# A change to a kernel

A Trainium2 kernel in raw Bass. Each change is traced through the code before it is run; then its result is given, and at the end why.

## The inputs

The reference program's inputs, by name, type and shape:

~~~text
L0_attn_hidden_states: float32 [8, 256, 128]
L0_attn_Wq: float32 [128, 128]
L0_attn_Wk: float32 [128, 128]
L0_attn_Wv: float32 [128, 128]
L0_attn_Wb: float32 [4, 128]
L0_attn_qconv_w: float32 [128, 4]
L0_attn_kconv_w: float32 [128, 4]
L0_attn_vconv_w: float32 [128, 4]
L0_attn_fir_short_w: float32 [4, 32, 3]
L0_attn_fir_long_w: float32 [4, 32, 63]
L0_attn_gate_w1: float32 [256, 160]
L0_attn_gate_b1: float32 [256]
L0_attn_gate_w2: float32 [16, 256]
L0_attn_log_temp: float32 [4]
L0_attn_base_bias: float32 [4, 4]
L0_attn_floor_raw: float32 [4, 4]
L0_attn_onorm_w: float32 [32]
L0_attn_Wo: float32 [128, 128]
L0_ffn_Wg: float32 [128, 8]
L0_ffn_W11: float32 [8, 128, 256]
L0_ffn_W12: float32 [8, 128, 256]
L0_ffn_W2: float32 [8, 256, 128]
~~~

## The kernel

This version passes the check below. Parts that the changes do not touch are left out, as marked.

~~~python
from contextlib import ExitStack
import concourse.bass as bass
from concourse import mybir
F32 = mybir.dt.float32
F32R = mybir.dt.float32r
ALU = mybir.AluOpType
ACT = mybir.ActivationFunctionType
AX = mybir.AxisListType
P = 128
B, L, D = 8, 256, 128
H, DH = 4, 32
C = 32
NPAIR = B // 2
TOK = 2 * L
NT = TOK // P
M = TOK // C
# ... lines 17 to 22 left out
E, FF = 8, 256
FC = FF // P
# ... lines 25 to 28 left out
def gv(*halves):
    return [(what, i) for i in halves for what in ("gate", "sig", "value", "fuse")]
def y(e):
    return [("y", e), ("add", e)]
def dgv(i):
    return [(what, i) for what in ("dgate", "dsig", "dvalue")]
START = [("t16t", 0), ("conv", 0), ("mix0", 1), ("t16", 0), ("y_out", 0), *dgv(10), ("mix1", 1), ("dfuse", 10),
         ("k_silu", 0), ("conv", 1), *dgv(11), ("mix2", 1), ("mix_sq", 1), ("dy", 4), ("dfuse", 11), ("scale0", 1),
         ("t32", 0), ("t32_add", 0), ("vb", 0), ("moved", 0), ("dadd", 4), *dgv(12), ("w", 0), ("w_out", 0),
         ("k_hc", 0), ("dy", 5), ("dfuse", 12), ("scale1", 1), ("conv", 2), *dgv(13), ("dadd", 5), ("out", 1),
         ("dfuse", 13)]
SCAN = [[("ln_cen", 1), ("ln_sq", 1), ("dy", 6), *dgv(14), ("dadd", 6), ("ln_var", 1), ("conv", 3)],
        [("dfuse", 14), *dgv(15), ("ln_out", 1), ("dfuse", 15)], [("x2t", 1), ("dy", 7), ("dadd", 7)],
        [("q_silu", 0), ("q_hc", 0), ("qk_sq", 0), ("norms", 0)],
        [("router", 1), ("beta", 0), ("tanh", 0), ("beta_hc", 0), ("dstore", 0)],
        [("gate", 0), ("sig", 0), ("value", 0), ("fuse", 0)],
        [("gate", 1), ("sig", 1), ("value", 1), ("fuse", 1), ("norm", 0), ("gate", 2)],
        [("sig", 2), ("value", 2), ("gate", 3), ("fuse", 2)], [("g", 0), ("weigh", 0)], [("g", 1), ("mask", 0)],
        [("sig", 3), ("value", 3), ("fuse", 3), ("centre", 0), ("square", 0)],
        [("y", 0), ("add", 0), ("centre", 3), ("spread", 0)], [("gate", 4), ("sig", 4), ("value", 4), ("fuse", 4)],
        [("gate", 5), ("square", 3), ("sig", 5), ("value", 5), ("spread", 3)], [("fuse", 5)],
        [("gate", 6), ("centre", 1), ("sig", 6), ("value", 6), ("square", 1)]]
TAIL = [("delta", 0), ("fuse", 6), ("centre", 2), ("spread", 1), ("square", 2), ("y", 1), ("gate", 7), ("sig", 7),
        ("value", 7), ("hidden_x", 0), ("spread", 2), ("fuse", 7), ("stats", 0), ("gate", 8), ("sig", 8),
        ("gelu_set", 0), ("hidden_s", 0), ("add", 1), ("value", 8), ("y", 2), ("gelu", 0), ("exp_set", 0), ("fuse", 8),
        ("logits", 0), ("add", 2), ("y", 3), ("gate", 9), ("exp_in", 0), ("exp", 0), ("sig", 9), ("value", 9),
        ("softmax", 0), ("fuse", 9), ("add", 3)]
rest = [("fir", channel) for channel in range(FIR_FIRST, DH)]
for items in SCAN[:-1]:
    if rest and not any(what == "g" for what, _ in items):
        items.append(rest.pop(0))
assert not rest
# ... lines 61 to 74 stand in the diff
    ctx = ExitStack()
    with ctx:
        def sb(name, *shape):
            return ctx.enter_context(nc.sbuf_tensor(name, [P, *shape], F32))
        def sem(name):
            return ctx.enter_context(nc.semaphore(name))
        def parts(room, *widths):
            at = 0
            for w in widths:
                yield room[:, at:at + w]
                at += w
        x_sb = sb("x_sb", 2 * B, D)
        xnp = sb("xnp", B, KS + L)
        v_hc = sb("v_hc", B, 2 + NC, DH)
# ... lines 89 to 94 left out
        late_sb = sb("late_sb", 3 * D + 2 * HID + 2 + 2 * H * NP + E + 2 * NP + 2)
        (wq_sb, wk_sb, wo_sb, w1x, w1s, b1_sb, w2r, wg_sb, bias_hc, floor_hc, logt, on_sb) = parts(
            late_sb, D, D, D, HID, HID, 2, 2 * H * NP, E, NP, NP, 1, 1)
# ... lines 98 to 102 left out
        w11_sb, w12_sb = sb("w11_sb", E, FF), sb("w12_sb", E, FF)
        w11_lo, w12_lo = sb("w11_lo", E, FF), sb("w12_lo", E, FF)
        w2_sb = sb("w2_sb", E * FC, D)
        temp, table_out = sb("temp", 4), sb("table_out", 2 * NPAIR)
# ... lines 107 to 112 left out
        before, after = sb("before", E, E), sb("after", E, E)
# ... lines 114 to 135 left out
        psq = sb("psq", NP, M, DH)
        pcen = toep_room[:, 0:NP * TOK].rearrange("p (a m d) -> p a m d", a=NP, m=M)
        xn = psq[:, :, :, :].rearrange("p a m d -> p (a m d)").rearrange("p (j d) -> p j d", d=D)
        xsq = w2_sb
        pmean, pvar = sb("pmean", NP, M), sb("pvar", NP, M)
        stats, stats_t = sb("stats", M, C), sb("stats_t", M, C)
        hm = sb("hm", 2, TOK)
        lg = sb("lg", M, C)
        lb = sb("lb", M, NP)
        g0, gm, g1, pr = sb("g0", M), sb("gm", M), sb("g1", M), sb("pr", M, NP)
        oh = sb("oh", M, DH)
        o_t = sb("o_t", TOK)
        x1_two = [sb(f"x1_{k}", NT, D) for k in range(2)]
        cen2 = sb("cen2", NT, D)
        sq2 = psq[:, NP - 1, :, :].rearrange("p m d -> p (m d)").rearrange("p (j d) -> p j d", d=D)
        st2 = sb("st2", 4, NT)
        x2t, x2_hi, x2_lo = sb("x2t", TOK), sb("x2_hi", TOK), sb("x2_lo", TOK)
        rs, rt, ru = sb("rs", NT, E), sb("rt", NT, E), sb("ru", NT, E)
        cmp, cmq = (lg[:, M // 2 * k:M // 2 * k + M // 2, :].rearrange("p m t -> p (m t)").rearrange(
            "p (j e f) -> p j e f", e=E, f=E) for k in range(2))
        sg = toep_room[:, NP * TOK:(NP + 2) * TOK].rearrange("p (k n) -> p k n", k=2)
        raw = v_room[:, 0:E * FF].rearrange("p (e f) -> p e f", e=E)
        fu = v_room[:, 0:4 * TOK].rearrange("p (k f n) -> p k f n", k=2, f=FC)
        ps = [ctx.enter_context(nc.psum_tensor(f"ps{i}", [P, 512], F32)) for i in range(8)]
        GATE, VALUE, YB = (5, 0), (6, 1), 7
        FIR = (2, 3, 5, 6)
        a_d = nc.dram_tensor("a_d", [M, P, C], F32).ap()
        t_d = nc.dram_tensor("t_d", [M, P, C], F32).ap()
        names = """early_loaded late_loaded expert_loaded x_first_loaded x_rest_loaded zeros_ready consts_ready pool_consts
        toep_loaded t_zeroed w_scaled
        xn_ready xt_done xt_copied v_proj v_silu v_ready short_first short_ready ln_cen ln_sq ln_ms ln_rs
        fir_done long_ready temp_act temp_vec stats_zero
        q_done k_done beta_done q_silu k_silu b_tanh bt_ready qk_ready qk_squared ms_ready rn_ready beta_ready kq_ready
        kb_ready nbm_ready g_done a_ready attn_ready at_ready aoff_ready a_stored a_items t_items t_stored t16_loaded
        moved vb_ready t16t_ready y_done y_ready t32_done t32_ready w_done w_ready u_done s_done o_done
        p_copied delta_ready cen_ready psq_ready stats_ready hmid_done hm_ready lg_done ex_in ex_out mix_ready
        osq_ready om_ready orn_ready mix_vec ot_ready wo_done x1_ready
        b_cen b_sq b_ms b_rs xn2_ready x2t_done x2t_ready x2_split w_split raw_loaded r_done r_in r_ex gate_done val_done sg_ready fu_ready
        y2_done acc_done out_stored v_vec a1_vec a2_vec b_vec a1_pool a1_dve""".split()
# ... lines 175 to 177 left out
        def freed(eng, name, value):
            if value > 0:
                eng.wait_ge(s[name], value)
# ... lines 181 to 190 left out
        def pipeline(body):
            for b in range(-1, NPAIR):
                of = [pair if 0 <= pair < NPAIR else None for pair in (b + 2, b + 1, b, b - 1)]
# ... lines 194 to 199 left out
        PARTS = (slice(0, NT), slice(NT, 2 * B))
        @block.sync
        def _(sp):
            sp.dma_start(x_sb[:, 0:NT, :], x_d[:, 0:NT, :]).then_inc(s["x_first_loaded"], 16)
# ... lines 204 to 206 left out
            sp.dma_start(x_sb[:, NT:2 * B, :], x_d[:, NT:2 * B, :]).then_inc(s["x_rest_loaded"], 16)
# ... lines 208 to 210 left out
            def first(u):
# ... lines 212 to 227 left out
                freed(sp, "y_done", u)
                freed(sp, "t16t_ready", u)
# ... lines 230 to 232 left out
            sp.wait_ge(s["v_ready"], NPAIR)
            sp.wait_ge(s["short_ready"], NPAIR)
            sp.dma_start(raw, w11.rearrange("e d f -> d e f")).then_inc(s["raw_loaded"], 16)
            for u in range(1, NPAIR):
                first(u)
        @block.gpsimd
        def _(pool):
# ... lines 240 to 269 left out
            link(pool.affine_select(out=before[:], in_=before[:], compare_op=ALU.is_gt, fill=0.0, base=0,
                                    pattern=[[1, E], [-1, E]], channel_multiplier=0))
            link(pool.affine_select(out=after[:], in_=after[:], compare_op=ALU.is_gt, fill=0.0, base=0,
                                    pattern=[[-1, E], [1, E]], channel_multiplier=0))
            link(pool.affine_select(out=id16[:], in_=id16[:], compare_op=ALU.is_equal, fill=0.0, base=0,
                                    pattern=[[1, HB], [-1, HB]], channel_multiplier=0))
            pool.memset(stats[:], 0.0).then_inc(s["consts_ready"], 1)
# ... lines 277 to 281 left out
            def first(u):
# ... lines 283 to 287 left out
                freed(pool, "y_done", u)
# ... lines 289 to 293 left out
                freed(pool, "t_stored", u * 32)
# ... lines 295 to 309 left out
            def body(u, t, b, c):
                if b is not None and t is not None:
                    mix_norm(b)
                if b is not None:
                    pool.wait_ge(s["b_ms"], b + 1)
                    pool.tensor_tensor(st2[:, 2, :], st2[:, 1, :], mh[:, 0:NT], ALU.pow).then_inc(s["b_rs"], 1)
                if u is not None:
                    norms(u)
                    first(u)
                if u is None and t is not None:
                    mix_norm(t)
            norms(0)
            first(0)
            pipeline(body)
        def two_banks(p, i):
            return p >= 2 or 4 <= i < (10, E * FC)[p]
        def bank_of(p, i):
            return i % 2 if two_banks(p, i) else 0
        def units_before(p, i):
            same = [p * E * FC + i - j for j in range(1, p * E * FC + i + 1)]
# ... lines 330 to 336 stand in the diff
            def heads(bank, col, n, lhs, rhs, **kw):
                for h in range(H):
                    q = slice(C * h, C * h + C)
                    ins = pe.matmul(bank[q, col:col + n], lhs(q), rhs(q), skip_group_check=True, **kw)
                return ins
            def chunks(ms, bank, n, lhs, rhs):
                for m in ms:
                    ins = heads(bank(m), n * m % 512, n, lambda q: lhs(q, m), lambda q: rhs(q, m),
                                start=True, stop=True)
                return ins
            def held():
                pe.wait_ge(s["pool_consts"], PADS_READY)
            pe.wait_ge(s["pool_consts"], ONES_READY)
            for _ in range(WARM):
                pe.matmul(ps[7][:, 0:P], ones[:], ones[:], start=True, stop=True)
            pe.wait_ge(s["pool_consts"], PADS_READY)
            def turn(i):
                pe.wait_ge(s["xn_ready"], min(i, 1) + 1)
                for j in range(NT):
                    ins = pe.transpose(ps[i][:, P * j:P * j + P], xn[:, NT * i + j, :], ident[:, :])
# ... lines 357 to 364 left out
            def conv(u, part):
                if part == 0:
                    pe.wait_ge(s["w_scaled"], 8)
                    freed(pe, "attn_ready", u)
                    if u == NPAIR - 1:
# ... lines 370 to 407 left out
            for i in range(1, NPAIR):
# ... lines 409 to 414 left out
            pe.wait_ge(s["v_ready"], NPAIR)
# ... lines 416 to 424 left out
            def body(u, t, b, c):
                u1 = None if u is None else u + 1
                (t1, t_16) = (None, None) if t is None else (t + 1, t * 16 + 16)
                def gate(i, p=b):
                    if p is None:
                        return
                    if i == 0:
                        pe.wait_ge(s["w_split"], 4)
                        pe.wait_ge(s["x2_split"], p * 2 + 2)
                    elif u is not None and two_banks(p, i) and not two_banks(p, i - 1):
                        pe.wait_ge(s["attn_ready"], u + 1)
                    freed(pe, "sg_ready", units_before(p, i))
                    expert_product(ps[GATE[bank_of(p, i)]], w11_sb, w11_lo, i).then_inc(s["gate_done"], 1)
                def value(i, p=b):
                    if p is None:
                        return
                    freed(pe, "fu_ready", units_before(p, i))
                    expert_product(ps[VALUE[bank_of(p, i)]], w12_sb, w12_lo, i).then_inc(s["val_done"], 1)
                def down(e, p=b):
                    if p is None:
# ... lines 445 to 457 stand in the diff
                                            w2_sb[:, FC * e + f, :], start=(f == 0), stop=(f == FC - 1))
                    ins.then_inc(s["y2_done"], 1)
                def later(step):
                    return lambda i: step(i, c)
                def g_half(half):
                    if u is not None:
                        scores(u1, half)
                def fir(c):
                    if b is None:
                        long_filter(c)
                def hidden_x(_):
                    if t is not None:
                        pe.wait_ge(s["delta_ready"], t + 1)
                        for k in range(2):
                            pe.matmul(ps[2 + k][:, :], w1x[:, P * k:P * k + P], xnp[:, bass.ds(t * 2, 2), KS:KS + L],
                                      start=True, stop=False)
                def hidden_s(_):
                    if t is not None:
                        pe.wait_ge(s["stats_ready"], t + 1)
                        for k in range(2):
                            pe.matmul(ps[2 + k][:, :], w1s[:, P * k:P * k + P],
                                      stats_t[:, :, :].rearrange("p m t -> p (m t)"),
                                      start=False, stop=True).then_inc(s["hmid_done"], 1)
                def logits(_):
                    if t is not None:
                        pe.wait_ge(s["hm_ready"], t * 2 + 2)
                        for k in range(2):
                            ins = pe.matmul(ps[4][:, :], w2e[:, k, :, :].rearrange("p h j -> p (h j)"), hm[:, k, :],
                                            start=(k == 0), stop=(k == 1))
                        ins.then_inc(s["lg_done"], 1)
# ... lines 488 to 494 stand in the diff
                                            start=True, stop=True)
                        ins.then_inc(s["wo_done"], 1)
                def project_qk(part):
                    if u is not None:
                        conv(u, part)
                def beta_out(_):
                    if u is not None:
                        project_beta(u)
                def t16_off(_):
                    if t is not None:
                        held()
                        freed(pe, "ex_in", t)
                        pe.wait_ge(s["aoff_ready"], t1)
# ... lines 508 to 511 left out
                    if t is not None:
                        held()
                        pe.wait_ge(s["y_ready"], t1)
                        pe.wait_ge(s["t16t_ready"], t1)
                        chunks(range(M), lambda m: ps[2], 32, lambda q, m: y_sb[q, m, :],
                               lambda q, m: t16_t[q, m, :]).then_inc(s["t32_done"], 1)
                def w(_):
                    if t is not None:
                        held()
                        pe.wait_ge(s["t32_ready"], t1)
                        pe.wait_ge(s["kb_ready"], t1)
                        chunks(range(M), lambda m: ps[3], 32, lambda q, m: kb[q, m, :],
                               lambda q, m: t32_t[q, m, :]).then_inc(s["w_done"], 1)
                def x2t_turn(_):
# ... lines 526 to 532 stand in the diff
                def router(_):
# ... lines 534 to 540 stand in the diff
                        ins.then_inc(s["r_done"], 1)
                steps = {"gate": gate, "value": value, "y": down, "g": g_half, "fir": fir, "hidden_x": hidden_x,
                         "hidden_s": hidden_s, "logits": logits, "out": output, "conv": project_qk, "beta": beta_out,
                         "t16": t16_off, "t32": t32, "w": w, "x2t": x2t_turn, "router": router,
                         "dgate": later(gate), "dvalue": later(value), "dy": later(down)}
                def run(items):
                    for what, i in items:
                        if what in steps:
                            steps[what](i)
# ... lines 550 to 555 stand in the diff
                        if n == 0:
                            pe.wait_ge(s["w_ready"], t1)
                            pe.wait_ge(s["vb_ready"], t1)
                            pe.wait_ge(s["moved"], t1)
                        else:
                            pe.wait_ge(s_ready[n - 1], t1)
                        for k in range(2):
                            m = k * NC + n
                            ins = heads(ps[4], DH * k, DH, lambda q: t32_t[q, m, :], lambda q: vb[q, m, :],
                                        start=True, stop=(n == 0))
                            if n:
# ... lines 567 to 573 stand in the diff
                        if n < NC - 1:
                            for k in range(2):
                                m = k * NC + n
                                ins = heads(ps[3], DH * k, DH, lambda q: kn[q, m, :], lambda q: u_sb[q, k, :],
                                            start=(n == 0 and k == 0), stop=(n == NC - 2))
                            ins.then_inc(s["s_done"], 1)
                        for k in range(2):
                            m = k * NC + n
                            if n:
                                heads(ps[2], DH * m, DH, lambda q: q_t[q, m, :], lambda q: s_sb[q, k, :],
                                      start=True, stop=False)
# ... lines 585 to 591 stand in the diff
        def _(act):
            half = "p (b l) -> p b l"
            def turn(i):
                act.wait_ge(s["xt_done"], i + 1)
                act.activation(xnp[:, 2 * i:2 * i + 2, KS:KS + L], ps[i][:, :].rearrange(half, b=2),
                               ACT.Copy).then_inc(s["xt_copied"], 1)
            act.wait_ge(s["pool_consts"], PADS_READY)
            for g in range(2):
                act.wait_ge(s["ln_cen"], g + 1)
                act.activation(xsq[:, PARTS[g], :], xn[:, PARTS[g], :], ACT.Square).then_inc(s["ln_sq"], 1)
                if g == 0:
                    turn(0)
            def project_v(i):
                act.wait_ge(s["v_proj"], i + 1)
# ... lines 606 to 633 left out
            for i in range(1, NPAIR):
                turn(i)
            for i in range(1, NPAIR):
# ... lines 637 to 640 left out
            act.activation(temp[:, 2:3], temp[:, 1:2], ACT.Exp, scale=-1.0).then_inc(s["temp_act"], 1)
# ... lines 642 to 650 left out
            def body(u, t, b, c):
                def gate(i, p=b):
                    if p is None:
                        return
                    act.wait_ge(s["gate_done"], p * E * FC + i + 1)
                    freed(act, "fu_ready", p * E * FC + i - 1)
# ... lines 657 to 664 left out
                def delta(_):
# ... lines 666 to 669 left out
                def square(p):
# ... lines 671 to 673 left out
                def hidden(_):
                    if t is not None:
                        for k in range(2):
                            act.wait_ge(s["hmid_done"], t * 2 + k + 1)
                            act.activation(hm[:, k, :], ps[2 + k][:, :], ACT.Gelu,
                                           bias=b1_sb[:, k:k + 1]).then_inc(s["hm_ready"], 1)
# ... lines 680 to 684 left out
                def exp_in(_):
                    if t is not None:
                        act.wait_ge(s["ex_in"], t + 1)
                        act.activation(pr[:, :, :], lb[:, :, :], ACT.Exp, scale=temp[:, 1:2]).then_inc(s["ex_out"], 1)
                def mix_sq(last):
# ... lines 690 to 708 left out
                def w_out(_):
                    if t is not None:
                        act.wait_ge(s["w_done"], t + 1)
                        act.activation(wneg_t[:, :, :], ps[3][:, :].rearrange(bank, m=M), ACT.Copy,
                                       scale=-1.0).then_inc(s["w_ready"], 1)
                def ln_sq(_):
                    if b is not None:
                        act.wait_ge(s["b_cen"], b + 1)
                        act.activation(sq2[:, :, :], cen2[:, :, :], ACT.Square).then_inc(s["b_sq"], 1)
                def x2t_out(_):
                    if b is not None:
                        act.wait_ge(s["x2t_done"], b + 1)
                        act.activation(x2t[:, :], ps[YB][:, :], ACT.Copy).then_inc(s["x2t_ready"], 1)
                def router(_):
                    if b is not None:
                        act.wait_ge(s["r_in"], b + 1)
                        act.activation(rt[:, :, :], rs[:, :, :], ACT.Exp).then_inc(s["r_ex"], 1)
                steps = {"reload": reload, "sig": gate, "fir": fir, "delta": delta, "square": square, "gelu": hidden, "exp": exp_in, "gelu_set": table(0, ACT.Gelu), "exp_set": table(1, ACT.Exp),
                         "mix_sq": mix_sq, "moved": moved, "k_silu": beside(k_silu), "q_silu": beside(q_silu),
                         "qk_sq": beside(qk_squares), "tanh": tanh, "y_out": y_out, "w_out": w_out, "ln_sq": ln_sq,
                         "x2t": x2t_out, "router": router, "dsig": lambda i: gate(i, c),
                         "dstore": lambda _: store(c)}
                def run(items):
                    for what, i in items:
                        if what in steps:
                            steps[what](i)
                def store(p):
                    if p is not None:
                        act.wait_ge(s["acc_done"], p * E + E)
                        act.dma_start(out_d[:, bass.ds(p * NT, NT), :], x1_two[p % 2][:, :, :]).then_inc(s["out_stored"], 16)
                if t is None:
# ... lines 740 to 745 stand in the diff
                        if n:
# ... lines 747 to 760 stand in the diff
        @block.vector
        def _(dve):
            def flat(a):
                return a.rearrange("p m c -> p (m c)")
            def scaled(dst, src, k):
                for j in range(4):
                    dve.tensor_tensor(dst[:, j, :], src, taps[:, k, j, :], ALU.mult).then_inc(s["w_scaled"], 1)
            norm = chained(dve, "v_vec", 0, 4 + 2 * NPAIR)
            def centre(g):
                part = PARTS[g]
                xt = x_sb[:, part, :]
                dve.wait_ge(s[("x_first_loaded", "x_rest_loaded")[g]], 16)
                norm(dve.tensor_reduce(st[:, 0, part], xt, AX.X, ALU.add))
                dve.scalar_tensor_tensor(xn[:, part, :], st[:, 0, part].unsqueeze(2).to_broadcast([P, part.stop - part.start, D]),
                                         -1.0 / D, xt, ALU.mult, ALU.add).then_inc(s["ln_cen"], 1)
            def variance(g):
                v = st[:, 1, PARTS[g]]
                dve.wait_ge(s["ln_sq"], g + 1)
# ... lines 779 to 786 left out
            centre(0)
# ... lines 788 to 794 left out
            centre(1)
# ... lines 796 to 820 left out
            def to_beta(u, chain):
                dve.wait_ge(s["b_tanh"], u + 1)
                freed(dve, "vb_ready", u)
                chain(dve.transpose(flat(beta[:, :, :]), flat(tb[:, :, :])))
                dve.tensor_scalar(beta[:, :, :], beta[:, :, :], 0.5, 0.5, ALU.mult, ALU.add).then_inc(s["beta_ready"], 1)
            def normalise(u, chain):
                dve.wait_ge(s["rn_ready"], u * 2 + 1)
                freed(dve, "moved", u)
# ... lines 829 to 836 left out
                freed(dve, "w_done", u)
# ... lines 838 to 900 left out
            step(dve.reciprocal(temp[:, 1:2], temp[:, 0:1]))
            step(dve.tensor_scalar(floor_hc, floor_hc, 0.05, None, ALU.mult))
            step(dve.tensor_copy(w2e[:, :, :, 0:NP], w2r.rearrange("p (k h j) -> p k h j", k=2, h=H)))
            step(dve.tensor_tensor(wo_sb, wo_sb, on_sb.to_broadcast([P, D]), ALU.mult))
            step.end()
            def body(u, t, b, c):
                if u is not None:
                    first = chained(dve, "a1_vec", u, A1_VEC)
                if t is not None:
                    chain = chained(dve, "a2_vec", t, A2_VEC)
                if b is not None:
                    chain_b = chained(dve, "b_vec", b, B_VEC)
                chain_m = {last: chained(dve, "mix_vec", pair, MIX_VEC)
                           for last in (0, 1) if (pair := mixed(t, b, last)) is not None}
                def weigh(_):
                    if b is None:
                        return
                    dve.wait_ge(s["r_ex"], b + 1)
                    chain_b(dve.tensor_reduce(st2[:, 3, :], rt[:, :, :], AX.X, ALU.add))
                    chain_b(dve.reciprocal(st2[:, 3, :], st2[:, 3, :]))
                    chain_b(dve.tensor_tensor(rt[:, :, :], rt[:, :, :], st2[:, 3, :].unsqueeze(2).to_broadcast([P, NT, E]),
                                              ALU.mult))
                    for j in range(NT):
                        of = rt[:, j:j + 1, :].to_broadcast([P, E, E])
                        oe = rt[:, j, :].unsqueeze(2).to_broadcast([P, E, E])
                        dve.tensor_tensor(cmp[:, j, :, :], of, oe, ALU.is_ge)
                        ins = dve.tensor_tensor(cmq[:, j, :, :], of, oe, ALU.is_gt)
                    chain_b(ins)
                    fl = "p j e f -> p j (e f)"
                    bc = [P, NT, E * E]
                    chain_b(dve.tensor_tensor(cmp[:, :, :, :].rearrange(fl), cmp[:, :, :, :].rearrange(fl),
                                              before[:, :, :].rearrange("p e f -> p (e f)").unsqueeze(1).to_broadcast(bc),
                                              ALU.mult))
                    chain_b(dve.tensor_tensor(cmq[:, :, :, :].rearrange(fl), cmq[:, :, :, :].rearrange(fl),
# ... lines 935 to 937 left out
                    chain_b(dve.tensor_reduce(ru[:, :, :], cmp[:, :, :, :], AX.X, ALU.add))
                    chain_b(dve.scalar_tensor_tensor(rs[:, :, :], ru[:, :, :], 1.5, rt[:, :, :], ALU.is_lt, ALU.mult))
                    chain_b(dve.tensor_reduce(st2[:, 3, :], rs[:, :, :], AX.X, ALU.add))
                    chain_b(dve.tensor_scalar(st2[:, 3, :], st2[:, 3, :], 1e-8, None, ALU.add))
                    chain_b(dve.reciprocal(st2[:, 3, :], st2[:, 3, :]))
                    chain_b(dve.tensor_tensor(rs[:, :, :], rs[:, :, :], st2[:, 3, :].unsqueeze(2).to_broadcast([P, NT, E]),
                                              ALU.mult))
                    chain_b.end()
                def value(i, p=b):
                    if p is None:
                        return
                    e, f = i // FC, i % FC
                    dve.wait_ge(s["sg_ready"], p * E * FC + i + 1)
                    dve.wait_ge(s["val_done"], p * E * FC + i + 1)
                    freed(dve, "y2_done", p * E + e - 1)
                    dve.tensor_tensor(fu[:, e % 2, f, :], sg[:, i % 2, :], ps[VALUE[bank_of(p, i)]][:, :],
                                      ALU.mult).then_inc(s["fu_ready"], 1)
                def down(e, p=b):
                    if p is None:
                        return
                    x1 = x1_two[p % 2]
                    dve.wait_ge(s["y2_done"], p * E + e + 1)
                    freed(dve, "acc_done", p * E + e)
                    for j in range(NT):
                        ins = dve.scalar_tensor_tensor(x1[:, j, :], ps[out_bank(p, e)][:, P * j:P * j + P], rs[:, j, e:e + 1],
                                                       x1[:, j, :], ALU.mult, ALU.add)
                    ins.then_inc(s["acc_done"], 1)
                def norm(_):
                    if u is not None:
                        normalise(u, first)
                def masked(_):
                    if u is not None:
                        masks(u, first)
                def path(p, pair):
                    if p == 2:
                        return delta_hc[:, :, :].rearrange("p (b n) d -> p b n d", b=2)
                    if p == 3:
                        return v_hc[:, bass.ds(pair * 2, 2), 2:2 + NC, :]
# ... lines 976 to 978 left out
                def centre(p):
# ... lines 980 to 989 left out
                    dve.tensor_scalar(stats[:, :, 2 * p], pmean[:, p, :], 1.0 / DH, None, ALU.mult)
                def spread(p):
# ... lines 992 to 995 left out
                    chain(dve.tensor_scalar(stats[:, :, 2 * p + 1], pvar[:, p, :], 1.0 / DH, None, ALU.mult))
                def stats_out(_):
                    if t is not None:
                        dve.transpose(flat(stats_t[:, :, :]), flat(stats[:, :, :])).then_inc(s["stats_ready"], 1)
                def exp_in(_):
# ... lines 1001 to 1007 left out
                    dve.tensor_tensor(lb[:, :, :], lb[:, :, :], g0[:, :].unsqueeze(2).to_broadcast([P, M, NP]),
                                      ALU.subtract).then_inc(s["ex_in"], 1)
                def softmax(_):
# ... lines 1011 to 1053 left out
                def output(_):
                    if b is not None:
                        dve.wait_ge(s["wo_done"], b + 1)
                        freed(dve, "out_stored", b * 16 - 16)
                        dve.tensor_tensor(x1_two[b % 2][:, :, :], ps[YB][:, :].rearrange("p (j d) -> p j d", j=NT),
                                          x_sb[:, bass.ds(b * NT, NT), :], ALU.add).then_inc(s["x1_ready"], 1)
# ... lines 1060 to 1080 left out
                def ln_cen(_):
                    if b is not None:
                        dve.wait_ge(s["x1_ready"], b + 1)
                        x1 = x1_two[b % 2]
                        chain_b(dve.tensor_reduce(st2[:, 0, :], x1[:, :, :], AX.X, ALU.add))
                        dve.scalar_tensor_tensor(cen2[:, :, :], st2[:, 0, :].unsqueeze(2).to_broadcast([P, NT, D]), -1.0 / D,
                                                 x1[:, :, :], ALU.mult, ALU.add).then_inc(s["b_cen"], 1)
                def ln_var(_):
# ... lines 1089 to 1092 left out
                def ln_out(_):
                    if b is not None:
                        dve.wait_ge(s["b_rs"], b + 1)
                        dve.tensor_tensor(cen2[:, :, :], cen2[:, :, :], st2[:, 2, :].unsqueeze(2).to_broadcast([P, NT, D]),
                                          ALU.mult).then_inc(s["xn2_ready"], 1)
                def x2_parts(_):
                    if b is not None:
                        dve.wait_ge(s["x2t_ready"], b + 1)
                        freed(dve, "val_done", b * E * FC)
                        dve.tensor_copy(x2_hi[:, :].bitcast(F32R), x2t[:, :]).then_inc(s["x2_split"], 1)
                        dve.wait_ge(s["x2_split"], b * 2 + 1)
                        dve.tensor_tensor(x2_lo[:, :].bitcast(F32R), x2t[:, :], x2_hi[:, :],
                                          ALU.subtract).then_inc(s["x2_split"], 1)
                def router(_):
                    if b is not None:
                        dve.wait_ge(s["r_done"], b + 1)
                        chain_b(dve.tensor_reduce(st2[:, 3, :], ps[YB][:, 0:NT * E].rearrange("p (j e) -> p j e", e=E),
                                                  AX.X, ALU.max))
                        dve.tensor_tensor(rs[:, :, :], ps[YB][:, 0:NT * E].rearrange("p (j e) -> p j e", e=E),
                                          st2[:, 3, :].unsqueeze(2).to_broadcast([P, NT, E]),
                                          ALU.subtract).then_inc(s["r_in"], 1)
                def parts_of(k):
                    if b is None:
                        high, low = ((w11_sb, w11_lo), (w12_sb, w12_lo))[k]
                        dve.wait_ge(s["raw_loaded"], 16 * k + 16)
                        dve.tensor_copy(high[:, :, :].bitcast(F32R), raw).then_inc(s["w_split"], 1)
                        dve.wait_ge(s["w_split"], 2 * k + 1)
                        dve.tensor_tensor(low[:, :, :].bitcast(F32R), raw, high[:, :, :],
                                          ALU.subtract).then_inc(s["w_split"], 1)
                steps = {"split": parts_of, "fuse": value, "add": down, "norm": norm, "mask": masked, "weigh": weigh, "centre": centre,
                         "spread": spread, "stats": stats_out, "exp_in": exp_in, "softmax": softmax, "mix0": mix(0),
                         "mix1": mix(1), "mix2": mix(2), "scale0": mean_square, "scale1": scale, "out": output,
                         "t16t": t16t, "vb": v_beta, "t32_add": t32_add, "k_hc": beside(k_hc), "q_hc": beside(q_hc),
                         "norms": beside(norms, first if u is not None else None), "beta_hc": beta_hc, "ln_cen": ln_cen,
                         "ln_var": ln_var, "ln_out": ln_out, "x2t": x2_parts, "router": router,
                         "dfuse": lambda i: value(i, c), "dadd": lambda e: down(e, c)}
                def run(items):
                    for what, i in items:
                        steps.get(what, lambda _: None)(i)
# ... lines 1132 to 1138 stand in the diff
_OUT = (B, L, D)
def kernel(**inputs):
    import numpy as np
    import concourse.bacc as bacc
    from concourse.bass_utils import run_bass_kernel_spmd
    a = {k.split("_", 2)[2]: np.asarray(v) for k, v in inputs.items()}
    def heads(v):
        return np.repeat(v.reshape(H, -1), C, axis=0)
    w1 = a["gate_w1"].T
    w1s = np.pad(w1[D:].reshape(NP, H, 2, HID).transpose(1, 0, 2, 3).reshape(H, 2 * NP, HID),
                 ((0, 0), (0, C - 2 * NP), (0, 0))).reshape(P, HID)
    early = np.concatenate([a["Wv"].T, a["Wb"].T, a["fir_short_w"].reshape(D, KS)], axis=1)
    late = np.concatenate([a["Wq"].T, a["Wk"].T, a["Wo"].T, w1[:D], w1s, a["gate_b1"].reshape(2, P).T,
                           a["gate_w2"].T.reshape(2, P, H * NP).transpose(1, 0, 2).reshape(P, 2 * H * NP), a["Wg"],
# ... lines 1153 to 1162 left out
    for name, v in laid:
        v = np.ascontiguousarray(v)
        arrays[f"in_{name}"] = v
        args.append(nc.dram_tensor(f"in_{name}", v.shape, mybir.dt.from_np(v.dtype), kind="ExternalInput").ap())
    args.append(nc.dram_tensor("out_y", _OUT, F32, kind="ExternalOutput").ap())
# ... lines 1168 to 1170 left out
~~~

## The check

Each version is built for the chip and then run in the instruction-level simulator with its race detector on. The run must end, and the outputs must be finite and agree with the reference within bounds. A version can fail by a data race, a semaphore race, a deadlock, NaN or inf, wrong values, a read of memory that it has not written, or a refusal by the build. The simulator fills memory that was never written with NaN and refuses most reads of bytes that still belong to an earlier tile.

## Change 1, to the kernel above

~~~diff
--- before.py
+++ after.py
@@ -61,14 +61,25 @@
 SCAN[6].append(("split", 0))
 SCAN[9].append(("reload", 0))
 SCAN[12].append(("split", 1))
-LAST_TAIL = TAIL + [("mix0", 0), ("gate", 10), ("sig", 10), ("value", 10), ("mix1", 0), ("fuse", 10), ("gate", 11),
-                    ("sig", 11), ("value", 11), ("mix2", 0), ("mix_sq", 0), ("y", 4), ("fuse", 11), ("gate", 12),
-                    ("sig", 12), ("value", 12), ("scale0", 0), ("add", 4), ("fuse", 12), ("y", 5), ("gate", 13),
-                    ("sig", 13), ("value", 13), ("add", 5), ("scale1", 0), ("fuse", 13)]
-ALONE = [("out", 1), ("dgate", 14), ("dsig", 14), ("dvalue", 14), ("ln_cen", 1), ("ln_sq", 1), ("dy", 6),
-         ("dfuse", 14), ("dgate", 15), ("dsig", 15), ("dvalue", 15), ("ln_var", 1), ("dadd", 6), ("dfuse", 15),
-         ("ln_out", 1), ("x2t", 1), ("dy", 7), ("dadd", 7), ("dstore", 0), ("router", 1), ("weigh", 0), *gv(0, 1, 2, 3)]
-for expert in range(E):
+LAST_SCAN = [[item for item in items if item not in (("centre", 1), ("square", 1))] for items in SCAN]
+LAST_SCAN[13].append(("centre", 1))
+LAST_SCAN[14].append(("square", 1))
+LAST_SCAN[15].append(("spread", 1))
+LAST_TAIL = [("delta", 0), ("centre", 2), ("gate", 7), ("fuse", 6), ("sig", 7), ("value", 7), ("hidden_x", 0),
+             ("square", 2), ("spread", 2), ("y", 1), ("gelu_set", 0), ("stats", 0), ("hidden_s", 0), ("fuse", 7),
+             ("gate", 8), ("gelu", 0), ("value", 8), ("add", 1), ("exp_set", 0), ("logits", 0), ("exp_in", 0),
+             ("gate", 9), ("exp", 0), ("value", 9), ("y", 2), ("sig", 8), ("softmax", 0), ("sig", 9), ("y", 3),
+             ("mix0", 0), ("gate", 10), ("fuse", 8), ("sig", 10), ("gate", 11), ("mix1", 0), ("value", 10), ("fuse", 9),
+             ("sig", 11), ("mix2", 0), ("value", 11), ("mix_sq", 0), ("y", 4), ("fuse", 10), ("gate", 12), ("sig", 12),
+             ("value", 12), ("scale0", 0), ("gate", 13), ("fuse", 11), ("sig", 13), ("value", 13), ("add", 2),
+             ("y", 5), ("scale1", 0)]
+ALONE = [("dadd", 3), ("out", 1), ("dgate", 14), ("ln_cen", 1), ("ln_sq", 1), ("dfuse", 12), ("dvalue", 14), ("dsig", 14),
+         ("ln_var", 1), ("dgate", 15), ("dfuse", 13), ("dsig", 15), ("dvalue", 15), ("ln_out", 1), ("dadd", 4),
+         ("x2t", 1), ("dy", 6), ("gate", 0), ("dfuse", 14), ("sig", 0), ("dfuse", 15), ("value", 0), ("router", 1),
+         ("fuse", 0), ("gate", 1), ("sig", 1), ("value", 1), ("dy", 7), ("dadd", 5), ("fuse", 1), ("weigh", 0),
+         ("gate", 2), ("sig", 2), ("value", 2), ("dadd", 6), ("gate", 3), ("sig", 3), ("fuse", 2), ("value", 3),
+         ("fuse", 3), ("dadd", 7), ("y", 0), *gv(4), ("dstore", 0), *gv(5), ("add", 0)]
+for expert in range(1, E):
     ALONE += [*y(expert), *gv(*(i for i in (2 * expert + 4, 2 * expert + 5) if i < E * FC))]
 PATHS = (0, 3, 1, 2)
 def build(nc, x, early, taps_row, late, toep_in, w11, w12, w2, out):
@@ -330,7 +341,13 @@
             same = [g for g in same if bank_of(*divmod(g, E * FC)) == bank_of(p, i)]
             return same[0] + 1 if same else 0
         def out_bank(p, e):
-            return (YB, 2)[e % 2] if p == NPAIR - 1 else YB
+            if p == NPAIR - 2:
+                return (YB, YB, YB, 2, 3, 4, 2, 3)[e]
+            return (4, 2, 3, YB)[e % 4] if p == NPAIR - 1 else YB
+        def adds_before(p, e):
+            g = p * E + e
+            same = [k for k in range(g) if out_bank(*divmod(k, E)) == out_bank(p, e)]
+            return same[-1] + 1 if same else 0
         OUT_AFTER, X2T_AFTER = 6, 7
         @block.tensor
         def _(pe):
@@ -445,13 +462,17 @@
                         return
                     pe.wait_ge(s["fu_ready"], p * E * FC + FC * e + FC)
                     yb = ps[out_bank(p, e)]
-                    if e == 0:
+                    if e == 0 or p == NPAIR - 1:
                         pe.wait_ge(s["r_in"], p + 1)
-                    if e == OUT_AFTER and p < NPAIR - 1:
+                    if p == NPAIR - 2 and e in (3, 4):
+                        pe.wait_ge(s["hm_ready"], NPAIR * 2)
+                    if p == NPAIR - 2 and e == 5:
+                        pe.wait_ge(s["ex_in"], NPAIR)
+                    if e == OUT_AFTER and p < NPAIR - 2:
                         pe.wait_ge(s["x1_ready"], p + 2)
-                    if e == X2T_AFTER and p < NPAIR - 1:
+                    if e == X2T_AFTER and p < NPAIR - 2:
                         pe.wait_ge(s["x2t_ready"], p + 2)
-                    freed(pe, "acc_done", p * E + e - (p == NPAIR - 1 and e > 0))
+                    freed(pe, "acc_done", adds_before(p, e))
                     for j in range(NT):
                         for f in range(FC):
                             ins = pe.matmul(yb[:, P * j:P * j + P], fu[:, e % 2, f, P * j:P * j + P],
@@ -488,7 +509,7 @@
                 def output(_):
                     if b is not None:
                         if c is not None:
-                            pe.wait_ge(s["acc_done"], c * E + OUT_AFTER)
+                            pe.wait_ge(s["acc_done"], c * E + (OUT_AFTER if c < NPAIR - 2 else 3))
                         pe.wait_ge(s["ot_ready"], b + 1)
                         for j in range(NT):
                             ins = pe.matmul(ps[YB][:, P * j:P * j + P], o_t[:, P * j:P * j + P], wo_sb,
@@ -526,7 +547,7 @@
                     if b is not None:
                         pe.wait_ge(s["xn2_ready"], b + 1)
                         if c is not None:
-                            pe.wait_ge(s["acc_done"], c * E + X2T_AFTER)
+                            pe.wait_ge(s["acc_done"], c * E + (X2T_AFTER if c < NPAIR - 2 else 3))
                         for j in range(NT):
                             ins = pe.transpose(ps[YB][:, P * j:P * j + P], cen2[:, j, :], ident[:, :])
                         ins.then_inc(s["x2t_done"], 1)
@@ -534,7 +555,8 @@
                     if b is not None:
                         pe.wait_ge(s["expert_loaded"], 16)
                         pe.wait_ge(s["x2t_ready"], b + 1)
-                        freed(pe, "acc_done", b * E)
+                        if b < NPAIR - 1:
+                            freed(pe, "acc_done", b * E)
                         for j in range(NT):
                             ins = pe.matmul(ps[YB][:, E * j:E * j + E], x2t[:, P * j:P * j + P], wg_sb,
                                             start=True, stop=True)
@@ -550,6 +572,7 @@
                 if t is None:
                     return run(ALONE)
                 run(START)
+                scan = SCAN if u is not None else LAST_SCAN
                 for n in range(NC):
                     if t is not None:
                         held()
@@ -567,7 +590,7 @@
                                 ins = heads(ps[4], DH * k, DH, lambda q: wneg_t[q, m, :], lambda q: s_sb[q, k, :],
                                             start=False, stop=True)
                         ins.then_inc(s["u_done"], 1)
-                    run(SCAN[2 * n])
+                    run(scan[2 * n])
                     if t is not None:
                         held()
                         pe.wait_ge(u_ready[n], t1)
@@ -585,7 +608,7 @@
                             ins = heads(ps[2], DH * m, DH, lambda q: attn_t[q, m, :], lambda q: u_sb[q, k, :],
                                         start=(n == 0), stop=True)
                         ins.then_inc(s["o_done"], 1)
-                    run(SCAN[2 * n + 1])
+                    run(scan[2 * n + 1])
                 run(TAIL if u is not None else LAST_TAIL)
             pipeline(body)
         @block.scalar
@@ -740,6 +763,7 @@
                     run(ALONE)
                     return store(b)
                 run(START)
+                scan = SCAN if u is not None else LAST_SCAN
                 for n in range(NC):
                     if t is not None:
                         act.wait_ge(s["u_done"], t * NC + n + 1)
@@ -747,14 +771,14 @@
                             act.wait_ge(s["o_done"], t * NC + n)
                         act.activation(u_sb[:, :, :], ps[4][:, 0:2 * DH].rearrange("p (b d) -> p b d", b=2),
                                        ACT.Copy).then_inc(u_ready[n], 1)
-                    run(SCAN[2 * n])
+                    run(scan[2 * n])
                     if t is not None and n < NC - 1:
                         act.wait_ge(s["s_done"], t * (NC - 1) + n + 1)
                         if n:
                             act.wait_ge(s["o_done"], t * NC + n + 1)
                         act.activation(s_sb[:, :, :], ps[3][:, 0:2 * DH].rearrange("p (b d) -> p b d", b=2),
                                        ACT.Copy).then_inc(s_ready[n], 1)
-                    run(SCAN[2 * n + 1])
+                    run(scan[2 * n + 1])
                 run(TAIL if u is not None else LAST_TAIL)
             pipeline(body)
             act.wait_ge(s["out_stored"], 16 * NPAIR)
@@ -1132,7 +1156,7 @@
                 if t is None:
                     return run(ALONE)
                 run(START)
-                for items in SCAN:
+                for items in SCAN if u is not None else LAST_SCAN:
                     run(items)
                 run(TAIL if u is not None else LAST_TAIL)
             pipeline(body)
~~~

### Trace

1. The hunks in diff order.
 - Tables: `LAST_SCAN` moves `("centre", 1)` and `("square", 1)` and adds `("spread", 1)`. `LAST_TAIL` and `ALONE` are reordered, touching `sg`, `fu`, `rs`, `x1_two` and banks 0 to 7.
 - `out_bank` gives pair 2 the banks 7,7,7,2,3,4,2,3 and pair 3 the banks 4,2,3,7 repeated. `adds_before` is new.
 - `down` on PE: waits on `r_in`, `hm_ready`, `ex_in`, `x1_ready`, `x2t_ready` and `acc_done`.
 - `output` and `x2t_turn`: `acc_done` threshold 3 for c = 2.
 - PE `router`: drops its `acc_done` wait for b = 3.
 - PE, ACT and DVE choose `scan`.

2. Iterations. With NPAIR = 4, `pipeline` runs (u,t,b,c) = (1,0,–,–), (2,1,0,–), (3,2,1,0), (–,3,2,1), (–,–,3,2). `LAST_SCAN` and `LAST_TAIL` run only in the fourth and `ALONE` only in the fifth.

3. `LAST_SCAN`. The comprehension makes fresh lists, so the appends leave `SCAN` alone. Centre order is 0, 3, 1, 2; square order is 0, 3, 1, 2; spread order is 0, 3, 1 and then 2 in the tail. That matches `PATHS`, so counted semaphores keep their meaning. The bodies of `centre` and `square` are partly left out. Nothing printed breaks.

4. Item coverage for pair 2. Gates 0 to 6 are in the scan, 7 to 13 in the tail, 14 and 15 as `dgate`. Fuses 0 to 5, then 6 to 11, then `dfuse` 12 to 15. y 0, then 1 to 5, then `dy` 6 and 7. Adds 0, then 1 and 2, then `dadd` 3 to 7. Each appears once and in order, so counter thresholds stay valid.

5. Does the tail deadlock? DVE `fuse 6` needs `y2_done` >= 2*8+3-1 = 18, that is y 1. PE reaches y 1 after gate 7 (sig 5), value 7 (fuse 5) and `hidden_x` (`delta_ready` 4, with the ACT step `delta` first in the tail). DVE is then in `fuse 6`, past centre 2. y 1 needs `fu_ready` 36 and `acc_done` 17, both met. The middle: y 3 needs `fu_ready` 40 (fuse 7) and `hm_ready` 8; gate 10 needs `sg_ready` 41 (sig 8); value 10 needs fuse 8, whose own wait is `y2_done` 19 (y 2, issued earlier). The last: value 13 needs `fu_ready` 44 (fuse 11), which waits for sig 11, value 11 and y 3. y 5 needs 44 too. No cycle among the printed waits.

6. Banks 2, 3 and 4 in pair 2. y 3 and y 4 overwrite the hidden sums in banks 2 and 3. The ACT reads end with `hm_ready` = 8, and `pe.wait_ge(s["hm_ready"], NPAIR * 2)` waits for 8. y 5 overwrites the logits in bank 4; `ex_in` >= 4 covers the DVE step, whose first lines are left out. y 6 gets `adds_before` = 20 (add 3 read bank 2) and y 7 gets 21. Pair 3: e 0 to 3 get 22, 23, 24, 19; e 4 to 7 get 25, 26, 27, 28. Every reuse is behind its add.

7. Bank 7 in `ALONE`. `output` waits `acc_done` >= 19, which is after pair 2's last add from bank 7 (e = 2). `x2t_turn` follows `xn2_ready`, which follows the DVE read of the projection. `router` follows `x2t_ready` 4. Pair 3's e = 3 waits `r_in` 4, after both DVE reads of bank 7. Dropping the router's `acc_done` wait is harmless for the bank, because pair 2's experts 5 to 7 are elsewhere. That wait also had another effect: with `acc_done` >= 24 no add of pair 2 could remain when the router result arrived. Which other memory depended on that?

8. Start of `ALONE`. `dadd 3` has `y2_done` 20. `dfuse 12` has y 4. `dvalue 14` waits `fu_ready` 45, which is `dfuse 12`; `dvalue 15` waits 46, which is `dfuse 13`. `x2_parts` waits `val_done` 48 before overwriting `x2_hi` and `x2_lo`, so pair 2's products are finished. `gate 0` waits `x2_split` 8. PE then issues `dy 6` (`fu_ready` 46, `acc_done` 20) before gate 0, and `fuse 0` waits `y2_done` 23, which is that `dy 6`. These are all reached.

9. Expert weights. The allocation is `rs, rt, ru = sb("rs", NT, E), ...`: one `rs`, not one per pair, while `x1_two` has two. DVE `down` reads `rs[:, j, e:e + 1]`. DVE `router` writes `dve.tensor_tensor(rs[:, :, :], ps[YB]..., ALU.subtract).then_inc(s["r_in"], 1)`. The old `ALONE` had `("dadd", 7)` before `("router", 1)`. The new DVE order is dadd 4, x2t, dfuse 14, dfuse 15, router, fuse 0, dadd 5, fuse 1, weigh, dadd 6, fuse 2, fuse 3, dadd 7. Pair 2's weights for experts 5, 6 and 7 are therefore overwritten before use: `dadd 5` would multiply by pair 3's logit minus its maximum, and dadd 6 and 7 by pair 3's normalised weights.

10. Is the read in `dadd 5` ordered after the router's write? Its waits are `y2_done` >= 22 (PE's y 5 in the previous iteration) and `acc_done` >= 21 (`dadd 4`, before the router). Between them, `fuse 0` waits `sg_ready` 49 and `val_done` 49. ACT issues sig 0 before its router step, and PE's value 0 precedes its router matmuls and waits only `fu_ready` 47. None of these follows `r_in` = 4. DVE first waits on something after that write in `weigh` (`r_ex` 4), which comes after `dadd 5`. The write and the [P,1] scalar read have no semaphore between them. The Trainium skill's Vector engine page says program order and the DRAIN do not make a same-engine read-after-write safe; it also says one intervening op removed the staleness on the chip, which is a timing observation and not a semaphore edge. The passing code places such waits itself, for example `dve.wait_ge(s["x2_split"], b * 2 + 1)` between a write and a read on DVE.

11. Remaining places. `dadd 6` and `dadd 7` read after `chain_b.end()`, so they are ordered but wrong. `x1_two[0]` for pair 2 and `x1_two[1]` for pair 3 stay apart, and `dstore` waits `acc_done` 24. New banks and operands are legal, being PSUM fp32 tiles of 512 columns.

12. Weighing. The fault is certain on every schedule: pair 2 loses its weights for three experts. Wrong values would show only at the final comparison. The unordered write and read of `rs` in `router` and `dadd 5` is met earlier, while the race detector is on. The forecast is a data race on `rs`, with wrong values as the alternative if the detector accepts order on the Vector queue.

Verdict before the run: it fails with a data race (chance of passing: 4 in 100).

### Result

The version failed with a data race.

~~~text
RaceCondition: Single-core race (core 0)
READ(rs) without proper synchronization with prior op WRITE(rs) which is DVE instruction #559, but this READ is only synchronized with DVE instructions through #558.
Prior Instruction I-6007 : DVE TensorTensor wait:S[b_vec]>=51 out=[dt.float32@rs_set:[[32, 128], [1, 32]]] in=[dt.float32@ps7_set:[[512, 128], [1, 32]], dt.float32@st2_set+12:[[16, 128], [1, 4], [0, 8]]] op=AluOpType.subtract  update:S[r_in]++1
Current Instruction I-6014 : DVE TensorScalarPtr wait:S[acc_done]>=21 out=[dt.float32@x1_0_set:[[512, 128], [1, 128]]] in=[dt.float32@ps4_set:[[512, 128], [1, 128]], dt.float32@rs_set+5:[[32, 128], [1, 1]], dt.float32@x1_0_set:[[512, 128], [1, 128]]] op0=AluOpType.mult reverse0=False op1=AluOpType.add reverse1=False apply_transpose=False is_tensor_scalar_addr=False is_scalar_tensor_tensor=True is_tensor_tensor_scan=False negate_second_output=False 
~~~

## Trying a fix

Steps 9 and 10 found it: I-6007, updating `r_in`, is `router`'s write of `rs`; I-6014, with `acc_done`>=21 and `rs_set+5`, is `dadd 5`. A wait would leave wrong weights, so each pair parity needs its own tensor; `ru`, needed only inside `weigh`, can be the second.

~~~diff
--- before.py
+++ after.py
@@ -163,4 +163,5 @@
         x2t, x2_hi, x2_lo = sb("x2t", TOK), sb("x2_hi", TOK), sb("x2_lo", TOK)
         rs, rt, ru = sb("rs", NT, E), sb("rt", NT, E), sb("ru", NT, E)
+        rs_two = (rs, ru)
         cmp, cmq = (lg[:, M // 2 * k:M // 2 * k + M // 2, :].rearrange("p m t -> p (m t)").rearrange(
             "p (j e f) -> p j e f", e=E, f=E) for k in range(2))
@@ -745,4 +746,5 @@
                 def router(_):
                     if b is not None:
+                        rs = rs_two[b % 2]
                         act.wait_ge(s["r_in"], b + 1)
                         act.activation(rt[:, :, :], rs[:, :, :], ACT.Exp).then_inc(s["r_ex"], 1)
@@ -940,4 +942,5 @@
                     if b is None:
                         return
+                    rs = rs_two[b % 2]
                     dve.wait_ge(s["r_ex"], b + 1)
                     chain_b(dve.tensor_reduce(st2[:, 3, :], rt[:, :, :], AX.X, ALU.add))
@@ -960,6 +963,6 @@
                                               ALU.mult))
                     chain_b(dve.tensor_tensor(cmp[:], cmp[:], cmq[:], ALU.add))
-                    chain_b(dve.tensor_reduce(ru[:, :, :], cmp[:, :, :, :], AX.X, ALU.add))
-                    chain_b(dve.scalar_tensor_tensor(rs[:, :, :], ru[:, :, :], 1.5, rt[:, :, :], ALU.is_lt, ALU.mult))
+                    chain_b(dve.tensor_reduce(rs[:, :, :], cmp[:, :, :, :], AX.X, ALU.add))
+                    chain_b(dve.scalar_tensor_tensor(rs[:, :, :], rs[:, :, :], 1.5, rt[:, :, :], ALU.is_lt, ALU.mult))
                     chain_b(dve.tensor_reduce(st2[:, 3, :], rs[:, :, :], AX.X, ALU.add))
                     chain_b(dve.tensor_scalar(st2[:, 3, :], st2[:, 3, :], 1e-8, None, ALU.add))
@@ -980,5 +983,5 @@
                     if p is None:
                         return
-                    x1 = x1_two[p % 2]
+                    x1, rs = x1_two[p % 2], rs_two[p % 2]
                     dve.wait_ge(s["y2_done"], p * E + e + 1)
                     freed(dve, "acc_done", p * E + e)
@@ -1130,4 +1133,5 @@
                 def router(_):
                     if b is not None:
+                        rs = rs_two[b % 2]
                         dve.wait_ge(s["r_done"], b + 1)
                         chain_b(dve.tensor_reduce(st2[:, 3, :], ps[YB][:, 0:NT * E].rearrange("p (j e) -> p j e", e=E),
~~~

Pair 3's router and `weigh` now write `ru`, while pair 2's remaining adds read `rs`. The rank counts replace the logits only after `r_ex`, when the exponential has read them, and the chained count is unchanged. No memory is added. The remaining risk is a left-out use of `rs` or `ru`, or a second race among the reordered items; the printed waits show neither, so a pass is likely. Chance of passing: 83 in 100.

The patched version passed the check.

The pass confirms that splitting `rs` by pair parity removes the reported race and that no further fault showed; a chip was not run. It cures the fault: pair 2's late adds keep their weights, no wait is added, and the overlap stays. Nothing is given up but `ru` as separate scratch. That `ru` is "needed only inside `weigh`" was a reading of the printed lines; the left-out ones could not be checked. The edits were tested only together.

## Why change 1 failed

A read on the Vector engine of bytes that an earlier Vector instruction wrote needs a wait that covers that write, on the read itself or earlier in the queue, or an explicit drain between the two; the detector's message reports a read of `rs` without either. Before the change, all of a pair's adds came ahead of the next `router`, and the PE router's wait for them held its result back, so one `rs` was enough.

A chip would be harmed: even with every write landed, three experts of pair 2 get pair 3's values. That follows from the code; not run.

The trace in hindsight. The forecast was right; step 9 holds, and so does the conclusion of step 10. One detail of step 10 is false: DVE's first wait that follows the write is not the one in `weigh` but the one in `fuse 1`, since `sg_ready` 50 comes from ACT's sig 1, which ACT issues after its router step has waited for `r_in` 4. `fuse 1` still comes after `dadd 5`, so the conclusion stands. The result settles the doubt in step 12: the detector does not accept queue order alone for a read after a write on the Vector engine. Step 3 on `centre` and `square`, and step 6 on the first lines of `exp_in`, rested partly on left-out lines; the patched version leaves both as they are.

To carry over. When a reordered schedule lets one pair's work run past the next pair's setup, check every buffer the late work still reads, not only the PSUM banks: here `x1_two` was doubled and `rs` was not.
